# A change to a kernel

A Trainium2 kernel in raw Bass. Each change is traced through the code before it is run; then its result is given, and at the end why.

## The inputs

From the reference program:

~~~python
kernel_name = 'mk_gnn_resnorm_d4_gnn_r8_f1b6bf'
~~~

The reference program's inputs, by name, type and shape:

~~~text
x: float32 [6250, 128]
src: int32 [100000]
dst: int32 [100000]
edge_attr_128: float32 [100000, 128]
L0_gnn_w1: float32 [128, 128]
L0_gnn_b1: float32 [128]
L0_gnn_we: float32 [128, 128]
L0_gnn_be: float32 [128]
L0_gnn_eps: float32 []
L0_gnn_gn_weight: float32 [128]
L0_gnn_gn_bias: float32 [128]
L0_gnn_gn_mean_scale: float32 [128]
L1_gnn_W_w: float32 [128, 128]
L1_gnn_W_b: float32 [128]
L1_gnn_a_w: float32 [256, 1]
L1_gnn_a_b: float32 [1]
L2_gnn_Wq: float32 [128, 128]
L2_gnn_bq: float32 [128]
L2_gnn_Wk: float32 [128, 128]
L2_gnn_bk: float32 [128]
L2_gnn_Wv: float32 [128, 128]
L2_gnn_bv: float32 [128]
L3_gnn_re_w1: float32 [384, 256]
L3_gnn_re_b1: float32 [256]
L3_gnn_re_w2: float32 [256, 128]
L3_gnn_re_b2: float32 [128]
L3_gnn_oe_w1: float32 [128, 256]
L3_gnn_oe_b1: float32 [256]
L3_gnn_oe_w2: float32 [256, 128]
L3_gnn_oe_b2: float32 [128]
L3_gnn_ea_w1: float32 [256, 256]
L3_gnn_ea_b1: float32 [256]
L3_gnn_ea_w2: float32 [256, 128]
L3_gnn_ea_b2: float32 [128]
~~~

## The kernel

This version passes the check below. Parts that the changes do not touch are left out, as marked.

~~~python
from contextlib import ExitStack
import numpy as np
import concourse.bass as bass
from concourse import mybir
from concourse.alu_op_type import AluOpType as ALU
F32 = mybir.dt.float32
BF16 = mybir.dt.bfloat16
I32 = mybir.dt.int32
ACT = mybir.ActivationFunctionType
AX = mybir.AxisListType
P = 128
N, E, D = 6250, 100000, 128
HID = 256
HEADS, HD = 8, 16
NT = 50
NP = NT * P
RT = (N + P - 1) // P
ET = (E + P - 1) // P
EP = ET * P
PAD_NODE = RT * P - 1
G = 4
GROUPS = 4
U = G * GROUPS
ITERS = 2 * -(-(ET + RT - 1) // (2 * U))
RING = 64
TILE_GROUPS = -(-ET // G)
CYCLES = -(-ET // U)
TILE_COLS = (CYCLES + 1) * U
# ... lines 29 to 34 stand in the diff
def semaphores(nc, c, prefix):
    taken = []
    def take(name):
        taken.append(nc.alloc_semaphore(prefix + name))
        return taken[-1]
    def give_back():
        nc.clear_and_free_semaphores(taken)
# ... lines 42 to 62 left out
def staggered(eng, per, *stages, loads=0):
    rounds = (min(lag + count for _, lag, count in stages) - loads) // per
    def fixed(turns):
        for t in turns:
            for stage, lag, count in stages:
                if 0 <= t - lag < count:
                    stage(*divmod(t - lag, per))
    fixed(range(loads))
    with eng.Fori(0, rounds) as m:
        for t in range(loads, loads + per):
            for stage, lag, _ in stages:
                stage(m + (t - lag) // per, (t - lag) % per)
    fixed(range(loads + rounds * per, max(lag + count for _, lag, count in stages)))
def load_steps(nc, eng, row, first, top, count=U):
    _, vals = nc.values_load_multi_w_load_instructions(
        row[0:1, bass.ds(first, count)], engines=[eng.engine], min_val=0, max_val=top,
        skip_runtime_bounds_check_because="the step table is clamped to this range when it is made")
    return vals
def phase_tables(nc, k, table0, table, agg):
    with ExitStack() as c:
# ... lines 83 to 100 left out
        base = sb("t_base", [P, SB], F32)
# ... lines 102 to 121 left out
        with nc.Block() as block:
            @block.sync
            def _(sp):
# ... lines 125 to 127 left out
                first = [(k.w["L0_gnn_w1t"][:], k.small["L0_gnn_w1t"]),
# ... lines 129 to 180 left out
                def link(ins):
                    n[0] += 1
                    ins.then_inc(chain, 1)
                    v.wait_ge(chain, n[0])
# ... lines 185 to 281 left out
            def _(pe):
                pe.wait_ge(rows, 1)
                for n in range(2):
                    for b, (first, past) in enumerate(((0, 512), (512, ET))):
                        mm = pe.matmul(k.psum[:, 2 * n + b, 0:past - first], k.ones[0:1, :], pair[0:1, n, first:past],
                                       start=True, stop=True)
                mm.then_inc(spread, 1)
                def multiply(g):
# ... lines 290 to 293 left out
                    for q in range(n):
                        mm = pe.matmul(k.psum[:, 6 + g % 2, q * D:(q + 1) * D], tile_t[:, g % 2, q, :],
# ... lines 296 to 298 left out
                for g, (at, n) in enumerate(quads):
                    if g >= 2:
                        pe.wait_ge(x_copied, g - 1)
                    for q in range(n):
                        mm = pe.transpose(k.psum[:, 4 + g % 2, q * P:(q + 1) * P], k.X[:, at + q, :], k.ident[:])
# ... lines 304 to 318 left out
def phase_linear(nc, k, name, X, W, cols, bias, OUT, tables=(), also=None, scale=1.0, parts=None, extra=(),
                 storing=None, after=None):
    with ExitStack() as c:
# ... lines 322 to 325 left out
        staged, turned, copied, product, added, stored = (
# ... lines 327 to 336 left out
        with nc.Block() as block:
            @block.vector
            def _(v):
# ... lines 340 to 342 left out
                def add(i, j):
# ... lines 344 to 346 left out
                    for b, to in kinds:
                        for at in range(0, SIZES[j], fit):
# ... lines 349 to 352 left out
                            if scale == 1.0:
                                ins = v.tensor_tensor(to_n, of_n, b_n, ALU.add)
                            else:
                                ins = v.scalar_tensor_tensor(out=to_n, in0=of_n, scalar=scale, in1=b_n, op0=ALU.mult, op1=ALU.add)
# ... lines 357 to 368 left out
            def _(pe):
                pe.sem_inc(product, NG)
                def turn(i, j):
# ... lines 372 to 374 left out
                    for q in range(SIZES[j]):
                        mm = pe.transpose(k.psum[:, j, q * P:(q + 1) * P], tile[:, j, q, :], k.ident[:])
                    mm.then_inc(turned, 1)
                def multiply(i, j):
# ... lines 379 to 381 left out
                    for q in range(SIZES[j]):
                        mm = pe.matmul(k.psum[:, banks[j] + q // fit, (q % fit) * cols:(q % fit + 1) * cols],
# ... lines 384 to 387 left out
            def _(a):
# ... lines 389 to 395 left out
                def make(part):
                    def make_part(i, j):
                        if part == 0:
                            a.wait_ge(added, len(kinds) * (NG * i + j + 1 + NG))
                        else:
                            a.wait_ge(reduced[part - 1], NG * i + j + 1)
                        nc.scalar.copy(parts[:, tiles(i, j), part, :], OUT[:, tiles(i, j), :]).then_inc(parted[part], 1)
# ... lines 403 to 408 left out
            def _(sp):
                for to, of in extra:
                    sp.dma_start(to, of).then_inc(stored, 16)
                if tables:
                    def store(i, j):
                        sp.wait_ge(added, len(kinds) * (NG * i + j + 1 + NG))
# ... lines 415 to 421 left out
def vector_chain(sem, v):
    n = [0]
    def link(ins):
        n[0] += 1
        ins.then_inc(sem, 1)
        v.wait_ge(sem, n[0])
    return link
class Norm:
# ... lines 430 to 438 left out
    def vector(self, link, v, Y, OUT):
        of_cut = lambda cut: (b[:, cut] for b in (self.mean, self.half, self.root, self.shift))
        for n, cut in enumerate(self.CUTS):
            for t in range(cut.start, cut.stop):
                ins = v.bn_stats(self.stats[:, t, :], Y[:, t, :])
            ins.then_inc(self.counted, 1)
# ... lines 445 to 450 left out
            v.tensor_scalar(mean, mean, 0.5, None, ALU.mult)
            v.tensor_scalar(root, root, 1.0 / D, EPS, ALU.mult, ALU.add)
            link(v.scalar_tensor_tensor(out=half, in0=half, scalar=0.25, in1=half, op0=ALU.mult, op1=ALU.mult))
            v.tensor_tensor(root, root, half, ALU.add).then_inc(self.ask, 1)
        for n, cut in enumerate(self.CUTS):
# ... lines 456 to 458 left out
            v.scalar_tensor_tensor(out=shift, in0=mean, scalar=-1.0, in1=root, op0=ALU.mult, op1=ALU.mult).then_inc(self.known, 1)
            for t in range(cut.start, cut.start + self.ON_VECTOR):
                ins = v.tensor_scalar(OUT[:, t, :], Y[:, t, :], self.mean[:, t:t + 1], self.root[:, t:t + 1],
                                      ALU.subtract, ALU.mult)
            ins.then_inc(self.done, 1)
    def scalar(self, a, Y, OUT):
# ... lines 465 to 467 left out
        for n, cut in enumerate(self.CUTS):
            a.wait_ge(self.known, n + 1)
            for t in range(cut.start + self.ON_VECTOR, cut.stop):
                ins = self.nc.scalar.activation(OUT[:, t, :], Y[:, t, :], ACT.Identity, bias=self.shift[:, t:t + 1],
                                                scale=self.root[:, t:t + 1])
            ins.then_inc(self.scaled, 1)
def phase_conv_edges(nc, k, table, agg, room, by_src):
    with ExitStack() as c:
# ... lines 476 to 478 left out
        ring = room[:, 0:RING * D].rearrange("p (u d) -> p u d", d=D)
        rows = room[:, RING * D:(RING + U) * D].rearrange("p (u d) -> p u d", d=D)
        ea = room[:, (RING + U) * D:(RING + 2 * U) * D].rearrange("p (j e) -> p j e", e=G * P)
        oh = sb("oh", [P, 2, G, P], F32)
        ea_in = [sem(f"ea_in{j}") for j in range(GROUPS)]
        row_in = k.row_in
        ea_free, row_free, idx_ready, pool_turn = sem("ea_free"), sem("row_free"), sem("idx_ready"), sem("pool_turn")
        product, summed, msg_ready, oh_ready, spread, added = (
# ... lines 487 to 493 stand in the diff
        of_ring = lambda j: ring[:, G * j:G * j + G, :]
        with nc.Block() as block:
            @block.sync
            def _(sp):
                def load(i, j):
                    sp.wait_ge(ea_free, PER * i + j + 1)
                    sp.dma_start(ea[:, j % GROUPS, :], k.ea_t[:, bass.ds((PER * i + j) * (G * P), G * P)]
                                 ).then_inc(ea_in[j % GROUPS], 16)
                staggered(sp, PER, (load, 0, TILE_GROUPS))
            @block.gpsimd
            def _(g):
                def gather(i, j):
                    if j % GROUPS == 0:
                        g.wait_ge(idx_ready, TURNS * i + j // GROUPS + 1)
                    g.wait_ge(row_free, PER * i + j + 1)
                    g.sem_inc(pool_turn, 1)
                    for q in range(G):
                        u = G * (j % GROUPS) + q
                        g.indirect_dma_start(out=rows[:, u, :], out_offset=None, in_=table,
                                             in_offset=bass.IndirectOffsetOnAxis(ap=idx[:, j // GROUPS % 2, u:u + 1], axis=0)
                                             ).then_inc(row_in[u], 16)
                staggered(g, PER, (gather, 0, TILE_GROUPS))
            @block.tensor
            def _(pe):
                pe.sem_inc(ea_free, GROUPS)
                pe.sem_inc(spread, 2)
                regs = {}
                def edge_product(i, j):
                    n = PER * i + j
                    pe.wait_ge(summed, n + 1)
                    pe.wait_ge(ea_in[j % GROUPS], 16 * (TURNS * i + j // GROUPS) + 16)
                    for q in range(G):
                        mm = pe.matmul(k.psum[:, j % 2, q * D:(q + 1) * D], ea[:, j % GROUPS, q * P:(q + 1) * P],
                                       k.w["L0_gnn_wet"][:], start=True, stop=True)
                    mm.then_inc(product, 1)
                    pe.wait_ge(product, n + 1)
                    pe.sem_inc(ea_free, 1)
                def sum_into_nodes(i, j):
                    n = PER * i + j
                    if j % GROUPS == 0:
                        regs["slot"] = load_steps(nc, pe, k.slot, n * G, RING - 1)
                    pe.wait_ge(msg_ready, min(n + 1, TILE_GROUPS) if isinstance(n, int) else n + 1)
                    pe.wait_ge(oh_ready, n + 1)
                    pe.wait_ge(added, G * n + G)
                    for q in range(G):
                        mm = pe.matmul(k.psum[:, 2 + j % 2, q * D:(q + 1) * D], oh[:, j % 2, q, :],
                                       ring[:, bass.ds(regs["slot"][G * (j % GROUPS) + q], 1), :], start=True, stop=True)
                    mm.then_inc(spread, 1)
                staggered(pe, PER, (edge_product, 0, TILE_GROUPS), (sum_into_nodes, 1, STEP_GROUPS), loads=1)
            @block.scalar
            def _(a):
                def act(i, j):
                    a.wait_ge(summed, PER * i + j + 3)
                    nc.scalar.activation(of_ring(j), of_ring(j), ACT.Silu).then_inc(msg_ready, 1)
# ... lines 548 to 555 stand in the diff
                v.sem_inc(row_free, GROUPS)
                v.sem_inc(added, 2 * G)
                for n in range(2):
                    v.tensor_copy(idx[:, n, :], k.tile_idx[:, n * U:(n + 1) * U]).then_inc(idx_ready, 1)
                rel, hi, live = k.rel_cols[:], k.hi_cols, oh[:].rearrange("p a q d -> p (a q d)")[:, 0:ST]
                v.tensor_scalar(live, rel, 0.0, None, ALU.is_ge).then_inc(marked, 1)
                v.wait_ge(marked, 1)
                v.scalar_tensor_tensor(out=live, in0=rel, scalar=float(P), in1=live, op0=ALU.is_lt, op1=ALU.mult).then_inc(marked, 1)
                v.wait_ge(marked, 2)
                v.scalar_tensor_tensor(out=hi, in0=hi, scalar=1.0, in1=live, op0=ALU.add, op1=ALU.mult).then_inc(marked, 1)
# ... lines 566 to 568 left out
                def match_high(i, j):
                    if j % GROUPS == 0:
                        v.tensor_scalar(same_high[:], k.hi_rows[:], k.lane[:, bass.ds(TURNS * i + j // GROUPS, 1)], None,
                                        ALU.is_equal).then_inc(matched, 1)
                def count_high(i, j):
                    if j % GROUPS == 2:
                        n = TURNS * i + j // GROUPS
                        v.wait_ge(matched, n + 1)
                        v.tensor_reduce(k.count[:, :, bass.ds(n, 1)], same_high[:], AX.X, ALU.add).then_inc(counted, 1)
                def one_hot(i, j):
                    n = PER * i + j
                    v.wait_ge(spread, n + 1)
                    v.tensor_tensor(oh[:, j % 2], k.lane[:].unsqueeze(1).to_broadcast([P, G, P]),
                                    k.rel_cols[:, bass.ds(n * G, G)].unsqueeze(2).to_broadcast([P, G, P]),
                                    ALU.is_equal).then_inc(oh_ready, 1)
                def message(i, j):
                    n = PER * i + j
                    v.wait_ge(product, n + 1)
                    for q in range(G):
                        v.wait_ge(row_in[G * (j % GROUPS) + q], 16 * (TURNS * i + j // GROUPS) + 16)
# ... lines 589 to 593 left out
                def next_idx(i, j):
                    n = TURNS * i + j // GROUPS + 2
                    if j % GROUPS == GROUPS - 1 and not (isinstance(n, int) and n >= CYCLES):
                        v.tensor_copy(idx[:, j // GROUPS % 2, :], k.tile_idx[:, bass.ds(n * U, U)]).then_inc(idx_ready, 1)
                regs = {}
                def add_sums(i, j):
                    n = PER * i + j
                    if j % GROUPS == 0:
                        regs["node"] = load_steps(nc, v, k.ek[1], n * G, RT - 1)
                    v.wait_ge(spread, n + 3)
                    for q in range(G):
                        t = regs["node"][G * (j % GROUPS) + q]
                        v.wait_ge(added, G * n + q + 2 * G)
                        v.tensor_tensor(agg[:, bass.ds(t, 1), :], agg[:, bass.ds(t, 1), :],
                                        k.psum[:, 2 + j % 2:3 + j % 2, q * D:(q + 1) * D], ALU.add).then_inc(added, 1)
# ... lines 609 to 611 left out
def phase_conv_nodes(nc, k, Y, S1):
    with ExitStack() as c:
# ... lines 614 to 616 left out
        total = sb("total", [P, 2, D], F32)
# ... lines 618 to 622 left out
        with nc.Block() as block:
# ... lines 624 to 666 left out
            def _(g):
                g.wait_ge(x_used, 1)
                g.tensor_tensor(k.X[:], k.X[:], k.b["L0_gnn_gn_bias"][:].unsqueeze(1).to_broadcast(wide), ALU.add).then_inc(x_biased, 1)
            @block.tensor
            def _(pe):
                for n in range(2):
                    pe.wait_ge(want, n + 1)
                    pe.matmul(k.psum[:, n, 0:D], k.ones[:], total[:, n, :], start=True, stop=True).then_inc(have, 1)
def phase_scores_nodes(nc, k, Hs, S, S2):
    with ExitStack() as c:
# ... lines 677 to 681 left out
        def _(g):
            g.tensor_tensor(S2, Hs, a_w[1], ALU.mult).then_inc(multiplied, 1)
        @block.vector
        def _(v):
            link = vector_chain(chain, v)
            link(v.tensor_tensor(S, Hs, a_w[0], ALU.mult))
# ... lines 688 to 690 left out
def phase_order(nc, k, room):
    with ExitStack() as c:
# ... lines 693 to 700 left out
        count16 = c.enter_context(nc.sbuf_tensor("o_count16", [P, SB, NT], BF16))
        digit = c.enter_context(nc.sbuf_tensor("o_digit", [P, 3, SB * NT], BF16))
        base, base_i, part_i = take([P, SB, NT]), take([P, SB * NT], I32), take([P, 3, SB * NT], I32)
        total, tiles_f, upto, first, junk = (take([P, NT]) for _ in range(5))
        tiles_i = take([P, NT], I32)
        node, nought = take([P, SB]), take([P, NT])
# ... lines 707 to 709 left out
        with nc.Block() as block:
            @block.tensor
            def _(pe):
# ... lines 713 to 718 left out
                for j in range(SB):
                    mm = pe.matmul(of(SB), k.ones16[:], count16[:, j, :], start=(j == 0), stop=(j == SB - 1))
                mm.then_inc(summed, 1)
            @block.vector
            def _(v):
                link = vector_chain(chain, v)
# ... lines 725 to 737 stand in the diff
                link(v.tensor_scalar(part_i[:, 0, :], base_i, 12, None, ALU.arith_shift_right))
                link(v.tensor_scalar(part_i[:, 1, :], base_i, 6, 63, ALU.arith_shift_right, ALU.bitwise_and))
                link(v.tensor_scalar(part_i[:, 2, :], base_i, 63, None, ALU.bitwise_and))
                v.tensor_copy(digit[:], part_i).then_inc(digits_known, 1)
                for j in range(SB):
                    link(v.tensor_scalar(junk[:, 0:RT], upto[:, 0:RT], k.step_no[:, j:j + 1], 0.0, ALU.is_le, ALU.add,
                                         accum_out=node[:, j:j + 1]))
                v.tensor_copy(table, node).then_inc(table_known, 1)
            @block.sync
            def _(sp):
# ... lines 748 to 755 left out
                sp.dma_start(k.order[0:1, :], k.order_dram[0:1, :]).then_inc(got, 16)
                sp.wait_ge(got, 16)
                sp.wait_ge(stored, 48)
def phase_permute(nc, k, H, scores, by_src, room, room16):
    G8 = 8
    PER = U // G8
    WIDE = NT + 1
    with ExitStack() as c:
# ... lines 764 to 778 left out
        spill = room[:, U * ROW + 2 * ST:U * ROW + 2 * ST + P]
        slot_of = room[:, U * ROW + 2 * ST + P:U * ROW + 2 * ST + 2 * P].bitcast(I32)
        part = c.enter_context(nc.sbuf_tensor("p_part", [P, 4, U], F32))
# ... lines 782 to 792 left out
        with nc.Block() as block:
            @block.sync
            def _(sp):
                sp.dma_start(k.soft[:, 0:1], k.small["L1_gnn_a_b"].to_broadcast([P, 1])).then_inc(bias_in, 16)
                with sp.Fori(0, ITERS) as i:
                    for j in range(PER):
# ... lines 799 to 802 left out
                        sp.dma_start(rel[:, j, :], rel_flat[:, at].to_broadcast([P, G8 * P])).then_inc(rel_in[j], 16)
                        sp.wait_ge(lo_used, PER * i + j + 1)
                        sp.sem_inc(sp_turn, 1)
                        sp.dma_start(lo[:, j, :], lo_flat[:, at].to_broadcast([P, G8 * P])).then_inc(lo_in[j], 16)
# ... lines 807 to 810 left out
            def _(pe):
                pe.sem_inc(placed_done, PER)
                regs = {}
# ... lines 814 to 816 left out
                        regs["node"] = load_steps(nc, pe, k.ek[1], i * U, RT - 1)
# ... lines 818 to 823 left out
                def score(i, j):
# ... lines 825 to 828 left out
                    for q in range(G8):
                        cols = k.psum[:, j, q * WIDE:(q + 1) * WIDE]
                        pe.matmul(cols[:, 0:NT], is_lo[:, j, q * P:(q + 1) * P], k.src_score[:], start=True, stop=True)
                        mm = pe.matmul(cols[:, NT:WIDE], is_rel[:, j, q * P:(q + 1) * P],
                                       k.dst_score[:, bass.ds(regs["node"][G8 * j + q], 1), :], start=True, stop=True)
                    mm.then_inc(scored, 1)
                def expand(i, j):
                    n = PER * i + j
                    for h in range(2):
                        pe.wait_ge(rows_ready, 2 * n + h + 1)
                        for q in range(G * h, G * h + G):
                            mm = pe.matmul(k.psum[:, 4 + 2 * j + h, (q % G) * D:(q % G + 1) * D],
                                           is_rel[:, j, q * P:(q + 1) * P], H[:, bass.ds(regs["node"][G8 * j + q], 1), :],
                                           start=True, stop=True)
                        mm.then_inc(expanded, 1)
# ... lines 844 to 868 left out
            def _(v):
                link_no = [0]
                def link(ins):
                    link_no[0] += 1
                    ins.then_inc(preset, 1)
                    v.wait_ge(preset, link_no[0])
                v.sem_inc(rel_used, PER)
                v.sem_inc(lo_used, PER)
                v.sem_inc(scored, PER)
                v.sem_inc(read, PER)
                v.sem_inc(place_read, PER)
                v.memset(mask[:, :, :, NT:WIDE], 1.0)
# ... lines 881 to 887 stand in the diff
                link(v.scalar_tensor_tensor(out=pen, in0=k.src_cols[:], scalar=float(N), in1=far, op0=ALU.is_ge, op1=ALU.add))
                link(v.tensor_scalar(pen, pen, 0.0, NEG, ALU.is_gt, ALU.mult))
                v.wait_ge(bias_in, 16)
                def matrices(i, j):
                    v.wait_ge(rel_in[j], 16 * i + 16)
                    v.wait_ge(rows_ready, 2 * (PER * i + j) + 2)
                    v.tensor_scalar(is_rel[:, j, :], rel[:, j, :], k.part[:, 0:1], None, ALU.is_equal).then_inc(rel_used, 1)
                def make_mask(i, j):
                    n = PER * i + j
                    v.wait_ge(placed_done, n + 1)
                    v.tensor_tensor(mask[:, j, :, 0:NT], k.lane[:, 0:NT].unsqueeze(1).to_broadcast([P, G8, NT]),
                                    k.hi_cols[:, eight(i, j)].unsqueeze(2).to_broadcast([P, G8, NT]),
                                    ALU.is_equal).then_inc(mask_ready, 1)
                def pick_place(i, j):
                    n = PER * i + j
                    v.wait_ge(placed_done, n + 1 + PER)
                    v.tensor_tensor(placed[:, j], k.psum[:, 2 + j, 0:G8 * NT].rearrange("p (q n) -> p q n", q=G8),
                                    mask[:, j, :, 0:NT], ALU.mult).then_inc(place_read, 1)
                def pick_score(i, j):
                    n = PER * i + j
                    v.wait_ge(scored, n + 1 + PER)
                    v.tensor_tensor(picked[:, j].rearrange("p q n -> p (q n)"), k.psum[:, j, 0:G8 * WIDE],
                                    mask[:, j].rearrange("p q n -> p (q n)"), ALU.mult).then_inc(read, 1)
                def sum_place(i, j):
                    v.wait_ge(place_read, PER * i + j + 1 + PER)
                    v.tensor_reduce(part[:, 0, G8 * j:G8 * j + G8], placed[:, j], AX.X, ALU.add).then_inc(chain, 1)
                def sum_score(i, j):
                    v.wait_ge(read, PER * i + j + 1 + PER)
                    v.tensor_reduce(part[:, 1, G8 * j:G8 * j + G8], picked[:, j], AX.X, ALU.add).then_inc(chain, 1)
                def bias(i, j):
                    v.wait_ge(chain, 4 * (PER * i + j) + 2)
                    v.tensor_scalar(part[:, 2, G8 * j:G8 * j + G8], part[:, 1, G8 * j:G8 * j + G8], k.soft[:, 0:1], None,
                                    ALU.add).then_inc(chain, 1)
                def source(i, j):
                    v.wait_ge(slot_free, PER * i + j + 1)
                    v.scalar_tensor_tensor(out=rows[:, G8 * j:G8 * j + G8, D + 1], in0=k.hi_cols[:, eight(i, j)], scalar=-float(P),
                                           in1=k.src_cols[:, eight(i, j)], op0=ALU.mult, op1=ALU.add)
                def leak(i, j):
                    at = slice(G8 * j, G8 * j + G8)
                    v.wait_ge(chain, 4 * (PER * i + j) + 3)
                    v.scalar_tensor_tensor(out=part[:, 3, at], in0=part[:, 2, at], scalar=0.01, in1=part[:, 2, at],
                                           op0=ALU.mult, op1=ALU.max).then_inc(chain, 1)
                def where(i, j):
                    v.tensor_tensor(idx[:, G8 * j:G8 * j + G8], part[:, 0, G8 * j:G8 * j + G8], far[:, eight(i, j)], ALU.add)
                def penalty(i, j):
# ... lines 933 to 935 left out
                    v.tensor_tensor(rows[:, at, D], part[:, 3, at], pen[:, eight(i, j)], ALU.add).then_inc(ready, 1)
# ... lines 937 to 940 left out
            def _(g):
                with g.Fori(0, ITERS) as i:
                    for u in range(U):
# ... lines 944 to 949 left out
                        g.indirect_dma_start(out=by_src, out_offset=bass.IndirectOffsetOnAxis(ap=idx[:, u:u + 1], axis=0),
# ... lines 951 to 953 left out
def phase_softmax(nc, k, scores):
    with ExitStack() as c:
# ... lines 956 to 958 left out
        e = scores[:, 0:STEPS]
        with nc.Block() as block:
            @block.vector
            def _(v):
# ... lines 963 to 969 left out
                link(v.tensor_scalar(m[:, 3:4], k.psum[:, 1, 0:1], -1.0, None, ALU.mult))
# ... lines 971 to 977 left out
            @block.tensor
            def _(pe):
                pe.wait_ge(ask, 1)
                pe.matmul(k.psum[0:1, 0, 0:P], m[:, 1:2], k.ident[:], start=True, stop=True).then_inc(told, 1)
                pe.wait_ge(ask, 2)
                pe.matmul(k.psum[:, 1, 0:1], k.ones[0:1, :], m[0:1, 2:3], start=True, stop=True).then_inc(told, 1)
# ... lines 984 to 1000 stand in the diff
                with sp.Fori(0, TURNS) as i:
                    for g in range(SLOTS):
                        sp.wait_ge(product, SLOTS * i + g + 1)
                        sp.dma_start(ring[:, g * G:(g + 1) * G, :], tiled[:, bass.ds((SLOTS * i + g) * G, G), :]
                                     ).then_inc(group_in[g], 16)
            @block.scalar
            def _(a):
                def weigh(i, g):
                    a.wait_ge(group_in[g], 16 * i + 16)
                    nc.scalar.activation(weight[:, g, :], ring[:, g * G:(g + 1) * G, D], ACT.Exp,
# ... lines 1011 to 1017 stand in the diff
                pipeline(a, TURNS, SLOTS, weigh, scale)
            @block.tensor
            def _(pe):
                pe.sem_inc(product, SLOTS)
                with pe.Fori(0, TURNS) as i:
                    for g in range(SLOTS):
# ... lines 1024 to 1058 stand in the diff
        norm = Norm(nc, c, sem, "b_")
        chain = sem("chain")
        with nc.Block() as block:
            @block.vector
            def _(v):
                link = vector_chain(chain, v)
                link(v.scalar_tensor_tensor(out=Y, in0=agg, scalar=k.soft[:, 5:6], in1=k.X[:], op0=ALU.mult, op1=ALU.add))
# ... lines 1066 to 1069 left out
def phase_heads_edges(nc, k, table, Q3, agg, AW, room, before):
    with ExitStack() as c:
# ... lines 1072 to 1077 left out
        oh = sb("oh", [P, 2, G, P], F32)
# ... lines 1079 to 1085 left out
        oht_ready, oh_ready, product, kq_ready, clipped, weighed, msg_ready, spread, added, zero, chain = (
            sem(n) for n in ("oht_ready", "oh_ready", "product", "kq_ready", "clipped", "weighed", "msg_ready", "spread",
                             "added", "zero", "chain"))
        rel_flat = k.rel_rows.rearrange("(o s) e -> o (s e)", o=1)
        sums = lambda j, q: k.psum[:, 2 + 2 * (j % 2) + q // 2, (q % 2) * AW:(q % 2 + 1) * AW]
        with nc.Block() as block:
            @block.sync
            def _(sp):
                with sp.Fori(0, ITERS) as i:
                    for j in range(GROUPS):
# ... lines 1096 to 1098 left out
                        sp.dma_start(rel[:, j, :], rel_flat[:, at].to_broadcast([P, G * P])).then_inc(rel_in[j], 16)
# ... lines 1100 to 1111 left out
            def _(pe):
                regs = {}
                def expand(i, j):
                    if j == 0:
                        regs["node"] = load_steps(nc, pe, k.ek[1], i * U, RT - 1)
# ... lines 1117 to 1119 left out
                    for q in range(G):
                        for part in range(3):
                            mm = pe.matmul(k.psum[:, j % 2, q * D:(q + 1) * D], oht[:, j % 2, q * P:(q + 1) * P],
                                           Q3[:, bass.ds(regs["node"][G * j + q], 1), part, :],
                                           start=(part == 0), stop=(part == 2))
                    mm.then_inc(product, 1)
                def sum_into_nodes(i, j):
                    n = GROUPS * i + j
                    pe.wait_ge(msg_ready, n + 1 + GROUPS)
                    pe.wait_ge(oh_ready, n + 1)
                    pe.wait_ge(added, G * n + G)
                    for q in range(G):
                        mm = pe.matmul(sums(j, q), oh[:, j % 2, q, :], msg[:, j % 2, q, :], start=True, stop=True)
                    mm.then_inc(spread, 1)
                pipeline(pe, ITERS, GROUPS, expand, sum_into_nodes, lags=(0, 2))
            @block.scalar
            def _(a):
                with a.Fori(0, ITERS) as i:
                    for j in range(GROUPS):
# ... lines 1139 to 1141 left out
                        nc.scalar.activation(msg[:, j % 2, :, D:D + HEADS], score[:, j % 2], ACT.Exp).then_inc(weighed, 1)
            @block.vector
            def _(v):
                v.memset(agg, 0.0).then_inc(zero, 1)
# ... lines 1146 to 1151 left out
                v.sem_inc(added, 2 * G)
                def stage(i, j):
                    v.tensor_copy(idx[:, G * j:G * j + G], k.src_cols[:, bass.ds(i * U + G * j, G)]).then_inc(idx_ready, 1)
                for j in range(GROUPS):
                    stage(0, j)
                def expand_matrix(i, j):
                    v.wait_ge(rel_in[j], 16 * i + 16)
                    v.tensor_scalar(oht[:, j % 2, :], rel[:, j, :], k.part[:, 0:1], None, ALU.is_equal).then_inc(oht_ready, 1)
# ... lines 1160 to 1185 left out
                regs = {}
# ... lines 1187 to 1189 left out
                            regs["node"] = load_steps(nc, v, k.ek[1], i * U, RT - 1)
# ... lines 1191 to 1220 left out
def phase_relation_edges(nc, k, table, D3, agg, before):
    with ExitStack() as c:
# ... lines 1223 to 1231 left out
        oh = k.early_cols[:, 0:2 * G * P].rearrange("p (b q e) -> p b q e", b=2, q=G)
# ... lines 1233 to 1236 left out
        oht_ready, oh_ready, product, summed, msg_ready, spread, added, zero = (
# ... lines 1238 to 1240 left out
        sums = lambda j, q: k.psum[:, 4 + 2 * (j % 2) + q // 2, (q % 2) * HID:(q % 2 + 1) * HID]
        with nc.Block() as block:
# ... lines 1243 to 1268 left out
            def _(pe):
                pe.sem_inc(product, GROUPS)
                regs = {}
                def hidden_product(i, j):
                    if j == 0:
                        regs["node"] = load_steps(nc, pe, k.ek[1], i * U, RT - 1)
# ... lines 1275 to 1277 left out
                    for q in range(G):
                        pe.wait_ge(ea_in[G * j + q], 16 * i + 16)
                        pe.matmul(hidden(j, q), ea[:, G * j + q, :], k.w["L3_gnn_re_w1"][:, 2 * HID:3 * HID], start=True, stop=False)
                        for part in range(3):
                            mm = pe.matmul(hidden(j, q), oht[:, j % 2, q * P:(q + 1) * P],
# ... lines 1283 to 1286 left out
                def sum_into_nodes(i, j):
# ... lines 1288 to 1291 left out
                    for q in range(G):
                        mm = pe.matmul(sums(j, q), oh[:, j % 2, q, :], msg[:, j % 2, q, :], start=True, stop=True)
# ... lines 1294 to 1302 left out
            def _(v):
# ... lines 1304 to 1334 left out
                regs = {}
# ... lines 1336 to 1338 left out
                            regs["node"] = load_steps(nc, v, k.ek[1], i * U, RT - 1)
# ... lines 1340 to 1348 left out
def phase_update_nodes(nc, k, x_kept, agg, Y, room):
    with ExitStack() as c:
# ... lines 1351 to 1367 left out
        weighed, folded, fold_copied, deg_turned, row_made, staged, turned, copied, hidden, active, product, added = (
            sem(n) for n in ("weighed", "folded", "fold_copied", "deg_turned", "row_made", "staged", "turned", "copied",
                             "hidden", "active", "product", "added"))
        x_in = [sem(f"x_in{n}") for n in range(2)]
        bank = lambda j, h: (k.psum[:, (3, 5, 7)[j] + h, 0:SIZES[j] * P] if SIZES[j] == 4 else
                             k.psum[:, (3, 5, 7)[j], h * SIZES[j] * P:(h + 1) * SIZES[j] * P])
        tiles = lambda i, j: bass.ds(ROUND * i + BASES[j], SIZES[j])
        with nc.Block() as block:
# ... lines 1376 to 1384 left out
            def _(pe):
# ... lines 1386 to 1389 left out
                for h in range(2):
                    mm = pe.matmul(k.psum[:, 4, h:h + 1], b_in[:, h * P:(h + 1) * P], re_b2[:], start=True, stop=True)
                mm.then_inc(folded, 1)
                def turn(i, j):
                    n = NG * i + j
                    pe.wait_ge(staged, n + 1)
                    for f in range(3):
                        pe.wait_ge(copied, 3 * n + f + 1)
                        for q in range(SIZES[j]):
                            mm = pe.transpose(k.psum[:, f, q * P:(q + 1) * P], tile[j][:, f, q * P:(q + 1) * P], k.ident[:])
                        mm.then_inc(turned, 1)
                def hide(i, j):
# ... lines 1402 to 1405 left out
                    for h in range(2):
                        half = slice(h * P, (h + 1) * P)
                        for f in range(3):
                            mm = pe.matmul(bank(j, h), w_in[:, f, half], tile_t[j][:, f, :], start=(f == 0), stop=(f == 2))
                        mm.then_inc(hidden, 1)
                def out(i, j):
                    n = NG * i + j
                    pe.wait_ge(active, 2 * n + 2)
                    for q in range(SIZES[j]):
                        for h in range(2):
                            mm = pe.matmul(bank(j, 0)[:, q * D:(q + 1) * D], hid[:, h, q * P:(q + 1) * P], w_out[:, h, :],
                                           start=(h == 0), stop=(h == 1))
                    mm.then_inc(product, 1)
                pipeline(pe, ROUNDS, NG, out, hide, turn, lags=(3, 1, 0))
            @block.scalar
            def _(a):
                def activate(i, j):
                    n = NG * i + j
                    for h in range(2):
                        a.wait_ge(weighed, 2 * n + h + 1)
# ... lines 1426 to 1429 left out
            def _(v):
# ... lines 1431 to 1436 left out
                v.sem_inc(added, NG)
                v.wait_ge(x_in[0], 16)
                def stage(i, j):
# ... lines 1440 to 1442 left out
                    for f in range(2):
                        ins = v.tensor_copy(tile[j][:, 1 + f, :].rearrange("p (t d) -> p t d", d=P),
                                            agg[:, tiles(i, j), f * P:(f + 1) * P])
                    ins.then_inc(staged, 1)
# ... lines 1447 to 1450 left out
                def weigh(i, j):
# ... lines 1452 to 1454 left out
                    for h in range(2):
                        v.wait_ge(hidden, 2 * n + h + 1)
                        v.scalar_tensor_tensor(out=hid[:, h, 0:SIZES[j] * P],
                                               in0=deg_rows[:, bass.ds((ROUND * i + BASES[j]) * P, SIZES[j] * P)],
                                               scalar=w_deg[:, h:h + 1], in1=bank(j, h), op0=ALU.mult, op1=ALU.add).then_inc(weighed, 1)
                def add(i, j):
                    v.wait_ge(product, NG * i + j + 2)
                    v.tensor_tensor(Y[:, tiles(i, j), :], bank(j, 0).rearrange("p (t d) -> p t d", d=D),
                                    b_out[:].unsqueeze(1).to_broadcast([P, SIZES[j], D]), ALU.add).then_inc(added, 1)
                def residual(i, j):
                    v.wait_ge(added, NG * i + j + 1 + NG)
# ... lines 1466 to 1499 left out
def build(nc, ap, out):
# ... lines 1501 to 1503 left out
    dram = lambda n, s, d: nc.dram_tensor(n, s, d, kind="Internal").ap()
    k.ek_dram = dram("ek_dram", (2, ST), I32)
    k.deg_dram = dram("deg_dram", (NT, P), F32)
    k.rel_rows = dram("rel_rows", (ST, P), BF16)
    k.digit_dram = dram("digit_dram", (3, ST, NT), BF16)
    k.order_dram = dram("order_dram", (1, ST), I32)
    k.lo_rows = dram("lo_rows", (ST, P), BF16)
    table0 = dram("table0", (NP, D), F32)
# ... lines 1512 to 1518 stand in the diff
        k.psum = c.enter_context(nc.psum_tensor("psum", [P, 8, 512], F32))
        k.lane_i, k.part_i = sb("lane_i", [P, P], I32), sb("part_i", [P, 1], I32)
        k.lane, k.part, k.minus_part = sb("lane", [P, P], F32), sb("part", [P, 1], F32), sb("minus_part", [P, 1], F32)
        k.ident, k.ones = sb("ident", [P, P], F32), sb("ones", [P, P], F32)
        k.earlier, k.ones16, k.worth = sb("earlier", [P, P], BF16), sb("ones16", [P, P], BF16), sb("worth", [P, P], BF16)
        k.worth_of, k.step_no = sb("worth_of", [P, 4], F32), sb("step_no", [P, SB], F32)
        k.hi_rows, k.count = sb("hi_rows", [P, SB, P], BF16), sb("count", [P, SB, ITERS], F32)
        k.soft, k.fill = sb("soft", [P, 8], F32), sb("fill", [P, ROW], F32)
        k.degree = sb("degree", [P, NT], F32)
        k.is_node = sb("is_node", [P, NT - RT + 1], F32)
# ... lines 1529 to 1532 left out
        k.order = k.slot
# ... lines 1534 to 1551 left out
        agg = half1(0)
        phase_tables(nc, k, tiled(table0), half1(1), agg)
# ... lines 1554 to 1575 left out
        AW = D + HEADS + 1
# ... lines 1577 to 1620 left out
~~~

## The check

Each version is built for the chip and then run in the instruction-level simulator with its race detector on. The run must end, and the outputs must be finite and agree with the reference within bounds. A version can fail by a data race, a semaphore race, a deadlock, NaN or inf, wrong values, a read of memory that it has not written, or a refusal by the build. The simulator fills memory that was never written with NaN and refuses most reads of bytes that still belong to an earlier tile.

## Change 1, to the kernel above

~~~diff
--- before.py
+++ after.py
@@ -29,6 +29,10 @@
 STEPS = ITERS * U
 SB = -(-(STEPS + U) // P)
 ST = SB * P
+PAIR = 2
+SLOTS = 10
+SORTED = PAIR * ((EP + RT * (PAIR * P - 1)) // (PAIR * P))
+SORTED = SLOTS * G * -(-SORTED // (SLOTS * G))
 ROW = D + 2
 EPS = 1e-5
 NEG = -3.0e38
@@ -487,7 +491,7 @@
             sem(n) for n in ("product", "summed", "msg_ready", "oh_ready", "spread", "added"))
         same_high = sb("same_high", [P, SB, P], BF16)
         matched, counted, marked, fill_done = sem("matched"), sem("counted"), sem("marked"), sem("fill_done")
-        filled = by_src[0:STEPS * P, :].rearrange("(t p) d -> p t d", p=P)
+        filled = by_src[0:SORTED * P, :].rearrange("(t p) d -> p t d", p=P)
         PER = RING // G
         TURNS = PER // GROUPS
         STEP_GROUPS = STEPS // G
@@ -548,8 +552,8 @@
                 def fill(i, j):
                     nc.scalar.dma_start(filled[:, bass.ds((PER * i + j) * G, G), :],
                                         k.fill[:].unsqueeze(1).to_broadcast([P, G, ROW])).then_inc(fill_done, 16)
-                staggered(a, PER, (act, 0, TILE_GROUPS), (fill, 0, STEP_GROUPS))
-                a.wait_ge(fill_done, 16 * STEP_GROUPS)
+                staggered(a, PER, (act, 0, TILE_GROUPS), (fill, 0, SORTED // G))
+                a.wait_ge(fill_done, 16 * (SORTED // G))
             @block.vector
             def _(v):
                 v.sem_inc(summed, 2)
@@ -725,13 +729,13 @@
                 link(v.memset(nought, 0.0))
                 v.tensor_copy(count16[:], k.count[:, :, 0:NT]).then_inc(cast, 1)
                 v.wait_ge(summed, 1)
-                link(v.tensor_scalar(total, k.psum[:, 0, SB * NT:(SB + 1) * NT], float(P - 1), None, ALU.add))
+                link(v.tensor_scalar(total, k.psum[:, 0, SB * NT:(SB + 1) * NT], float(PAIR * P - 1), None, ALU.add))
                 link(v.tensor_copy(tiles_i, total))
-                link(v.tensor_scalar(tiles_i, tiles_i, 7, None, ALU.arith_shift_right))
+                link(v.tensor_scalar(tiles_i, tiles_i, 8, None, ALU.arith_shift_right))
                 link(v.tensor_copy(tiles_f, tiles_i))
                 link(v.tensor_tensor_scan(upto, tiles_f, nought, 0.0, ALU.add, ALU.add))
                 link(v.tensor_tensor(first, upto, tiles_f, ALU.subtract))
-                link(v.scalar_tensor_tensor(out=base, in0=first.unsqueeze(1).to_broadcast([P, SB, NT]), scalar=float(P),
+                link(v.scalar_tensor_tensor(out=base, in0=first.unsqueeze(1).to_broadcast([P, SB, NT]), scalar=float(PAIR * P),
                                             in1=k.psum[:, 0, 0:SB * NT].rearrange("p (j h) -> p j h", h=NT),
                                             op0=ALU.mult, op1=ALU.add))
                 link(v.tensor_copy(base_i, base.rearrange("p j h -> p (j h)")))
@@ -881,7 +885,7 @@
                 link(v.tensor_scalar(slot_of, k.lane_i[:], U - 1, None, ALU.bitwise_and))
                 link(v.tensor_copy(spill, slot_of))
                 link(v.tensor_scalar(spill, spill, float(P), None, ALU.mult))
-                link(v.tensor_scalar(spill, spill, k.part[:, 0:1], float(STEPS * P), ALU.add, ALU.add))
+                link(v.tensor_scalar(spill, spill, k.part[:, 0:1], float(SORTED * P), ALU.add, ALU.add))
                 link(v.scalar_tensor_tensor(out=far.rearrange("p (b e) -> p b e", e=P),
                                             in0=k.hi_cols.rearrange("p (b e) -> p b e", e=P), scalar=0.0,
                                             in1=spill.unsqueeze(1).to_broadcast([P, SB, P]), op0=ALU.is_lt, op1=ALU.mult))
@@ -984,17 +988,20 @@
                 pe.wait_ge(expd, 1)
                 pe.matmul(k.psum[:, 2, 0:1], k.ones[:], m[:, 4:5], start=True, stop=True).then_inc(told, 1)
 def phase_attend(nc, k, by_src, agg, room):
-    SLOTS = 8
-    TURNS = STEPS // (SLOTS * G)
+    TURNS = SORTED // (SLOTS * G)
+    PAIRS = G // PAIR
+    ON_SCALAR = G - 1
+    BANKS = SLOTS // 2
     with ExitStack() as c:
         sem = semaphores(nc, c, "a_")
         ring = room[:, 0:SLOTS * G * ROW].rearrange("p (s d) -> p s d", d=ROW)
         oh = room[:, SLOTS * G * ROW:SLOTS * G * (ROW + P)].rearrange("p (b q e) -> p b q e", b=SLOTS, q=G)
         weight = c.enter_context(nc.sbuf_tensor("a_weight", [P, SLOTS, G], F32))
-        tiled = by_src[0:STEPS * P, :].rearrange("(t p) d -> p t d", p=P)
+        tiled = by_src[0:SORTED * P, :].rearrange("(t p) d -> p t d", p=P)
         group_in = [sem(f"group_in{n}") for n in range(SLOTS)]
         weighed, scaled, oh_ready, product, added, zero = (
             sem(n) for n in ("weighed", "scaled", "oh_ready", "product", "added", "zero"))
+        sums = lambda g, h: k.psum[:, g % BANKS:g % BANKS + 1, h * D:(h + 1) * D]
         with nc.Block() as block:
             @block.sync
             def _(sp):
@@ -1011,7 +1018,7 @@
                                          bias=k.soft[:, 3:4]).then_inc(weighed, 1)
                 def scale(i, g):
                     a.wait_ge(weighed, SLOTS * i + g + 1)
-                    for q in range(G):
+                    for q in range(ON_SCALAR):
                         ins = nc.scalar.activation(ring[:, g * G + q, 0:D], ring[:, g * G + q, 0:D], ACT.Copy,
                                                    scale=weight[:, g, q:q + 1])
                     ins.then_inc(scaled, 1)
@@ -1024,35 +1031,39 @@
                         n = SLOTS * i + g
                         pe.wait_ge(oh_ready, n + 1)
                         pe.wait_ge(scaled, n + 1)
-                        pe.wait_ge(added, G * n + G)
+                        pe.wait_ge(added, PAIRS * n + PAIRS)
                         for q in range(G):
-                            mm = pe.matmul(k.psum[:, g, q * D:(q + 1) * D], oh[:, g, q, :], ring[:, g * G + q, 0:D],
-                                           start=True, stop=True)
+                            mm = pe.matmul(sums(g, q // PAIR)[:, 0, :], oh[:, g, q, :], ring[:, g * G + q, 0:D],
+                                           start=(q % PAIR == 0), stop=(q % PAIR == PAIR - 1))
                         mm.then_inc(product, 1)
             @block.vector
             def _(v):
                 v.memset(agg, 0.0).then_inc(zero, 1)
                 v.wait_ge(zero, 1)
-                v.sem_inc(added, SLOTS * G)
+                v.sem_inc(added, BANKS * PAIRS)
                 regs = {}
                 def one_hot(i, g):
                     v.wait_ge(group_in[g], 16 * i + 16)
                     v.wait_ge(product, SLOTS * i + g + 1)
-                    v.tensor_tensor(oh[:, g], k.lane[:].unsqueeze(1).to_broadcast([P, G, P]),
-                                    ring[:, g * G:(g + 1) * G, D + 1:D + 2].to_broadcast([P, G, P]),
-                                    ALU.is_equal).then_inc(oh_ready, 1)
+                    v.tensor_tensor(oh[:, g, 0:ON_SCALAR], k.lane[:].unsqueeze(1).to_broadcast([P, ON_SCALAR, P]),
+                                    ring[:, g * G:g * G + ON_SCALAR, D + 1:D + 2].to_broadcast([P, ON_SCALAR, P]),
+                                    ALU.is_equal)
+                    v.wait_ge(weighed, SLOTS * i + g + 1)
+                    for q in range(ON_SCALAR, G):
+                        ins = v.tensor_scalar(oh[:, g, q, :], k.lane[:], ring[:, g * G + q, D + 1:D + 2], weight[:, g, q:q + 1],
+                                              ALU.is_equal, ALU.mult)
+                    ins.then_inc(oh_ready, 1)
                 def add(i, g):
                     n = SLOTS * i + g
-                    if g * G % U == 0:
-                        regs["node"] = load_steps(nc, v, k.order, n * G, NT - 1)
+                    if g == 0:
+                        regs["node"] = load_steps(nc, v, k.order, n * PAIRS, NT - 1, SLOTS * PAIRS)
                     v.wait_ge(product, n + 1 + SLOTS)
-                    for q in range(G):
-                        t = bass.ds(regs["node"][g * G % U + q], 1)
-                        v.wait_ge(added, G * n + q + SLOTS * G)
-                        v.tensor_tensor(agg[:, t, :], agg[:, t, :], k.psum[:, g:g + 1, q * D:(q + 1) * D],
-                                        ALU.add).then_inc(added, 1)
+                    for h in range(PAIRS):
+                        t = bass.ds(regs["node"][g * PAIRS + h], 1)
+                        v.wait_ge(added, PAIRS * (n + BANKS) + h)
+                        v.tensor_tensor(agg[:, t, :], agg[:, t, :], sums(g, h), ALU.add).then_inc(added, 1)
                 pipeline(v, TURNS, SLOTS, one_hot, add, lags=(0, 3), loads=3)
-                v.wait_ge(added, STEPS + SLOTS * G)
+                v.wait_ge(added, PAIRS * (SORTED // G + BANKS))
 def phase_attend_nodes(nc, k, agg, Y):
     with ExitStack() as c:
         sem = semaphores(nc, c, "b_")
@@ -1512,7 +1523,7 @@
     table_kv = dram("table_kv", (NP, 2 * D), F32)
     table_ps = dram("table_ps", (NP, HID), F32)
     x_dram = dram("x_dram", (NP, D), F32)
-    by_src = dram("by_src", ((STEPS + U) * P, ROW), F32)
+    by_src = dram("by_src", ((SORTED + U) * P, ROW), F32)
     tiled = lambda t: t.rearrange("(t p) d -> p t d", p=P)
     with ExitStack() as c:
         sb = lambda n, s, d: c.enter_context(nc.sbuf_tensor(n, s, d))
~~~

### Trace

1. The diff, hunk by hunk.
- Constants: PAIR=2, SLOTS=10 and SORTED are new.
- `filled`: view of `by_src`, SORTED·P rows.
- `fill`: count becomes SORTED//G, and so does the `fill_done` wait.
- phase_order: rounding, shift and base scale move from 128 to 256 rows.
- `spill`: starts at SORTED·P.
- phase_attend head: TURNS, PAIRS, ON_SCALAR, BANKS, `ring`, `oh`, `weight`, `sums`.
- `scale`: three of four tiles.
- PE: accumulates pairs into bank g%5, waits on `added`.
- Vector: `one_hot` split in two, a new `weighed` wait, 20 node registers, two adds per group.
- `by_src`: (SORTED+U)·P rows.

2. Constants. ET=782, EP=100096, RT=49, ITERS=52, STEPS=832, SB=7, ST=896. SORTED is first 2·((100096+12495)//256)=2·439=878, then rounded to 40·22=880. Then SORTED//G=220, TURNS=22, PAIRS=2, BANKS=5, ON_SCALAR=3. Can rounding per node overflow? At most (EP+49·255)/256 gives 439 pairs, and 440 are available.

3. Fill. `staggered` has counts 196 and 220, so rounds=(196-0)//16=12, and the tail runs t=192..219. `act` stops at 195 and `fill` at 219. The last DMA covers tiles 876..879 of 880. The final wait is 16·220, equal to all increments. Could partial completions satisfy it early? It is the full total, so every engine's last increment is needed. The writes end before the block does.

4. Sort positions. `total` + 255 shifted right by 8 is the ceiling over 256. `upto` counts pairs, `first` is the starting pair, and base = first·256 + prefix. Largest base is below 112640; its digits are at most 27, 63 and 63, exact in BF16. Spill indices run from 112640 to at most 114687, inside 896·128=114688 rows and exact in fp32. The arguments of the scatter at lines 951 to 953 are left out; nothing printed shows a stale limit there.

5. Order table. `node` counts `upto[:, 0:RT]` entries at or below the step, so past the last pair it is 49=NT-1, which `load_steps` allows and which indexes tile 49 of 50. Pairs 0..439 lie within 896 entries. The load starts at n·PAIRS=20i, last 420, count 20, ending at 440. Is `regs["node"]` used with a stale turn? `add` has lag 3 and loads=3. The body of `pipeline` is left out; if it splits rounds as the printed `staggered` does, the loop body begins with add g=0 and ends with g=9, so each load serves its own trip, and the tail (t=213..222) begins with g=0 as well. Twenty live values instead of sixteen is a moderate growth; the old body held two loads of 16.

6. Space in `room`. The new need is 40·130+40·128=10320 columns, the old 8256. The conv phase uses (64+32)·128=12288 columns of its own `room`. The call that passes this one is left out, so no overflow can be shown. `a_weight` grows by 32 bytes.

7. PSUM. `sums(g,h)` uses bank g%5, columns h·128..h·128+127. Because 10 is a multiple of 5, group n always uses bank n%5. Does the second `start=True` spoil the first pair? The Trainium skill states that it clears the written bits of the whole bank, not data. The order is q0 start, q1 add, q2 start, q3 add; pair 0 is complete before q2 clears bits, and matmuls complete in program order. No later matmul adds to pair 0.

8. Bank reuse. PE waits `added` ≥ 2n+2 with seed 10.
- n=0: 2 is met.
- n=4: 10 is met.
- n=5: 12 needs both adds of group 0, the former holder of bank 0.
- n=219: 440 needs 430 real adds, through group 214.

So PE never writes a bank that the Vector engine is still reading. Vector reads group n only after `product` ≥ n+11, and PE's next groups up to n+4 are in other banks.

9. Vector's waits. Add (n,h) waits for 2(n+5)+h = 10+2n+h, exactly the seed plus the adds before it, so consecutive adds to the same `agg` tile are ordered. The last wait is 2·(220+5)=450=10+440. Operand shapes are [P,1,D] on all three, with one PSUM input.

10. New `one_hot`. The first instruction writes q=0..2 with shapes [P,3,P]. The second writes q=3 as (lane equals ring's D+1 column) times weight. Both pointer scalars are [P,1] F32 views (`weight` is F32, and ring holds F32 rows), matching the rule of one shared dtype. Who writes `weight[:, g, 3]` first? `weigh`, and `v.wait_ge(weighed, SLOTS * i + g + 1)` orders it. Does `oh_ready` on the second cover the first? The Vector queue is strict FIFO and the held increment is on the last instruction of one stream; the second also follows the first in completion, as with the `bn_stats` run whose last instruction alone increments. PE reading all four is covered.

11. Algebra of q=3. Its ring row is left unscaled because `scale` now stops at 3, while its one-hot carries the weight. Product equals the old result, and no tile is scaled twice. PE reads ring tile 3 after `oh_ready`, which follows Vector's `group_in` wait.

12. Overwriting `weight[:, g]`. Can `weigh` for n+10 run while `one_hot` n still reads it? `weigh` waits for `group_in`; that DMA waits for `product` ≥ n+11, meaning PE group n is done; PE group n waited for `oh_ready` ≥ n+1, incremented by the reading instruction. The chain orders the pair. The same chain covers `ring` and `oh`.

13. Deadlock. Vector at t=n runs one_hot(n), which needs weigh(n), loaded after PE group n-10, long supplied since add(n-4) awaited PE n-4. Then add(n-3) needs PE n-3, which needs one_hot(n-3), scale(n-3) and adds through n-8; Vector has issued adds through n-4. Scalar waits for no new Vector semaphore. At n=0..2 only seeds are needed from PE. The cycle is open everywhere.

14. Unfilled positions. `filled` covers tiles 0..879, and attend reads exactly 22·40=880, so no unwritten DRAM row is read. Spill rows are never read.

15. Weighing. No fault follows from the printed lines. The riskiest new access is Vector's read of `weight[:, g, q:q+1]`, closed by the `weighed` wait forward and by the product/group_in chain backward. The residual risk is hidden: `room`'s width, scatter bounds and register room. The forecast is a pass.

Verdict before the run: it passes the check (chance of passing: 85 in 100).

### Result

The version passed the check. It also gave the right result on a Trainium2 chip.

## Why change 1 passed

A near version failed with a data race:

~~~text
PsumBankConflict: PSUM bank conflict (core 0): DVE READ(psum) and the earlier PE WRITE(psum) both use PSUM bank 0, partitions 0-31, and nothing orders them: the earlier instruction is PE instruction #4586 and engine DVE is only synchronized with PE instructions through #4582.
Prior Instruction I-6768 :  PE Matmult out=[dt.float32@psum_set+384:[[4096, 128], [1, 128]]] in=[dt.float32@R3_set+910:[[19200, 128], [1, 128]], dt.float32@R3_set+6096:[[19200, 128], [1, 128]]] start_tensor_calc=False stop_tensor_calc=True tile_size=(128, 128) tile_position=(0, 0)  update:S[a_product]++1
[cut]
~~~

From that version to this one:

~~~diff
--- before.py
+++ after.py
@@ -992,4 +992,5 @@
     PAIRS = G // PAIR
     ON_SCALAR = G - 1
+    BANKS = SLOTS // 2
     with ExitStack() as c:
         sem = semaphores(nc, c, "a_")
@@ -1001,5 +1002,5 @@
         weighed, scaled, oh_ready, product, added, zero = (
             sem(n) for n in ("weighed", "scaled", "oh_ready", "product", "added", "zero"))
-        sums = lambda g, h: k.psum[:, g // 2:g // 2 + 1, (g % 2) * PAIRS * D + h * D:(g % 2) * PAIRS * D + (h + 1) * D]
+        sums = lambda g, h: k.psum[:, g % BANKS:g % BANKS + 1, h * D:(h + 1) * D]
         with nc.Block() as block:
             @block.sync
@@ -1040,5 +1041,5 @@
                 v.memset(agg, 0.0).then_inc(zero, 1)
                 v.wait_ge(zero, 1)
-                v.sem_inc(added, SLOTS * PAIRS)
+                v.sem_inc(added, BANKS * PAIRS)
                 regs = {}
                 def one_hot(i, g):
@@ -1060,8 +1061,8 @@
                     for h in range(PAIRS):
                         t = bass.ds(regs["node"][g * PAIRS + h], 1)
-                        v.wait_ge(added, PAIRS * n + h + SLOTS * PAIRS)
+                        v.wait_ge(added, PAIRS * (n + BANKS) + h)
                         v.tensor_tensor(agg[:, t, :], agg[:, t, :], sums(g, h), ALU.add).then_inc(added, 1)
                 pipeline(v, TURNS, SLOTS, one_hot, add, lags=(0, 3), loads=3)
-                v.wait_ge(added, PAIRS * (SORTED // G) + SLOTS * PAIRS)
+                v.wait_ge(added, PAIRS * (SORTED // G + BANKS))
 def phase_attend_nodes(nc, k, agg, Y):
     with ExitStack() as c:
~~~

The change is most fragile where PE refills a PSUM bank that the Vector engine still reads. `sums` puts group n in bank `g % BANKS`, so banks return every five groups. `v.sem_inc(added, BANKS * PAIRS)` seeds 10, and `pe.wait_ge(added, PAIRS * n + PAIRS)` makes group 5 wait for 12, that is, for both adds of group 0. Groups 1 to 4 use other banks.

In the near version, `g // 2` and `(g % 2) * PAIRS * D` put groups 0 and 1 in bank 0, and the seed `SLOTS * PAIRS` is 20. Group 1 waits for only 4, so nothing holds it back while group 0 is read. The message's PE write starts at column 384 of bank 0 with start False and stop True, which fits group 1, h=1, q=3. It is PE #4586, while DVE is synchronized only through #4582, four earlier, so likely the last matmul of group 0. The DVE instruction is not named; likely it is an add of group 0.

The deciding rule is in the message and the Trainium skill's PSUM page alike: two engines must be ordered per bank and quadrant, even at disjoint columns. That page measures such overlaps as hardware errors; the near version's behaviour on a chip is not shown.

The trace in hindsight. The forecast was right. Step 8 decided it: bank n%5, group 5 waiting for 12 against a seed of 10, and group 219 waiting for 440, which needs 430 real adds, through group 214. Step 7 closes the written-bits question, step 9 the order of the adds, and steps 10 and 12 the `weight` reads both ways.



Left-out lines carried part of step 4 (scatter arguments), step 5 (the body of `pipeline`) and step 6 (the width of `room`); "moderate growth" of registers in step 5 was a guess. The pass settles these for this build and simulator run, and the chip gave the right result. The trace did not name the failing layout, two groups per bank, but its bank-by-bank count excludes it.

To carry over. When a change packs accumulation groups into PSUM banks, check that PE's wait for each group covers the adds of the last group that used its bank, so that PE cannot write any column of a bank while the Vector engine reads another column of it. Here that takes both the layout, which returns to a bank only after all five have been used, and a seed equal to the adds of five groups; with two successive groups in one bank, as in the near version, a seed of 10 would still let group 1 through.
